# A change to a kernel

A Trainium2 kernel in raw Bass. Each change is traced through the code before it is run; then its result is given, and at the end why.

## The inputs

From the reference program:

~~~python
kernel_name = 'mk_xattn_seq_d4_seqx_r8_e28e34'
~~~

The reference program's inputs, by name, type and shape:

~~~text
x: float32 [128, 64, 128]
ctx_1024: float32 [128, 64, 128]
L0_xattn_Wq: float32 [128, 128]
L0_xattn_bq: float32 [128]
L0_xattn_Wk: float32 [128, 128]
L0_xattn_bk: float32 [128]
L0_xattn_Wv: float32 [128, 128]
L0_xattn_bv: float32 [128]
L0_xattn_Wo: float32 [128, 128]
L0_xattn_bo: float32 [128]
L0_xattn_ln1_g: float32 [128]
L0_xattn_ln1_b: float32 [128]
L0_xattn_W1: float32 [128, 512]
L0_xattn_b1: float32 [512]
L0_xattn_W2: float32 [512, 128]
L0_xattn_b2: float32 [128]
L0_xattn_ln2_g: float32 [128]
L0_xattn_ln2_b: float32 [128]
L1_xattn_Wq: float32 [128, 128]
L1_xattn_bq: float32 [128]
L1_xattn_Wk: float32 [128, 128]
L1_xattn_bk: float32 [128]
L1_xattn_Wv: float32 [128, 128]
L1_xattn_bv: float32 [128]
L1_xattn_Wo: float32 [128, 128]
L1_xattn_bo: float32 [128]
L1_xattn_W1: float32 [128, 512]
L1_xattn_b1: float32 [512]
L1_xattn_W2: float32 [512, 128]
L1_xattn_b2: float32 [128]
L2_xattn_Wt: float32 [128, 128]
L2_xattn_bt: float32 [128]
L2_xattn_Wv: float32 [128, 128]
L2_xattn_bv: float32 [128]
L2_xattn_Wg: float32 [128, 256]
L2_xattn_bg: float32 [128]
L2_xattn_gamma: float32 [128]
L2_xattn_beta: float32 [128]
L3_xattn_wq: float32 [128, 1024]
L3_xattn_wk: float32 [128, 1024]
L3_xattn_wv: float32 [128, 1024]
L3_xattn_wo: float32 [1024, 128]
L3_xattn_norm_w: float32 [128]
~~~

## The kernel

This version passes the check below. Parts that the changes do not touch are left out, as marked.

~~~python
from contextlib import ExitStack
import concourse.bass as bass
from concourse import mybir
F32 = mybir.dt.float32
F32R = mybir.dt.float32r
BF16 = mybir.dt.bfloat16
ALU = mybir.AluOpType
ACT = mybir.ActivationFunctionType
AX = mybir.AxisListType
P = 128
B, L = 128, 64
GB = 8
TOK = GB * L
CH = TOK // P
G = B // GB
FT = 4
PAIRS = 8
LN_EPS = 1e-5
RMS_EPS = 1e-6
SCALE8 = 8.0 ** -0.5
NBANK = 8
NSLOT = 4
NSLOT_T = 2
DEPTH = 4
VEC = {n: i for i, n in enumerate(
    ["bq0", "bk0", "bv0", "bo0", "ln1_g", "ln1_b", "b2_0", "ln2_g", "ln2_b",
     "bq1", "bk1", "bv1", "bo1", "b2_1", "bt", "bvis", "bg", "gamma", "beta", "norm_w"]
    + [f"b1_{l}_{j}" for l in range(2) for j in range(FT)])}
SQ = ["Wq0", "Wv0", "Wo0", "Wq1", "Wv1", "Wo1", "WtT", "WvisT", "WgtT", "WgvT"]
WCOL = {n: i * P for i, n in enumerate(SQ)}
_at = len(SQ) * P
for _n, _w in [("W1_0", 512), ("W2_0", 512), ("W1_1", 512), ("W2_1", 512), ("wo3", 1024)]:
    WCOL[_n] = _at
    _at += _w
WCOLS = _at
SPLIT = {"Wk0": 0, "Wk1": 128, "wk3": 256, "wv3": 1280, "wq3": 2304}
SPLIT_COLS = 3328
SQ_COLS, FIRST_SPLIT = len(SQ) * P, 2 * P
CCOL = {"ident": 0, "causal": 128, "m_sa": 192, "m_c": 196, "m_a": 200, "m_v": 202, "rows": 330}
CCOLS = 330 + 128
def order(phase):
    chain = [("load",)]
    for l in range(2):
        chain += [("q", l)] + [("k", 0), ("v", 0)] * (1 - l) + [("att", l, s) for s in range(GB + DEPTH)] \
            + [("attout", l)]
        if l == 0:
            chain += [("lnT", 0), ("lnZ", 0), ("lnF", 0)]
        chain += [("ffn", l)]
        if l == 0:
            chain += [("lnT", 1), ("lnZ", 1), ("lnF", 1)]
    chain += [("tp",), ("agree",), ("gate", 0), ("gate", 1), ("gate", 2), ("lnT", 2), ("lnZ", 2), ("lnF", 2)]
    early = {("pool",): ("att", 0, 4), ("vis",): ("att", 0, 8), ("gv",): ("att", 0, 11),
             ("v", 1): ("q", 1), ("k", 1): ("lnZ", 1)}
    for step, before in early.items():
        chain.insert(chain.index(before) + 1, step)
    finish = [("rms",)] + [("q3", p) for p in range(PAIRS)] + [("rms_rows",)] + [("att3", s) for s in range(GB + DEPTH)] \
        + [("out3", k) for k in range(CH)]
    finish_after = {("k", 0): 1, ("att", 0, 0): 1, ("att", 0, 1): 1, ("att", 0, 4): 1,
                    ("att", 0, 7): 6, ("vis",): 1, ("att", 0, 9): 1, ("att", 0, 10): 1, ("gv",): 1,
                    ("attout", 0): 1, ("lnT", 0): 1, ("lnZ", 0): 1, ("lnF", 0): 1, ("ffn", 0): 2,
                    ("lnT", 1): 1, ("lnZ", 1): 1, ("lnF", 1): 1, ("q", 1): 1, ("att", 1, 7): 1,
                    ("att", 1, 8): 1}
    kv = [("k3", p) for p in range(PAIRS)] + [("v3", b) for b in range(GB)]
    kv_after = {("att", 1, 11): 2, ("ffn", 1): 1, ("tp",): 1, ("agree",): 1, ("gate", 0): 3,
                ("gate", 1): 2, ("gate", 2): 2, ("lnT", 2): 1, ("lnZ", 2): 3}
    if phase == "last":
        return finish
    weave(chain, kv, kv_after)
    if phase == "body":
        weave(chain, finish, finish_after)
    return chain
def weave(steps, fillers, after):
    assert sum(after.values()) == len(fillers)
    fillers = list(fillers)
    for step, n in after.items():
        i = steps.index(step) + 1
        steps[i:i] = fillers[:n]
        del fillers[:n]
def tiles_of(step):
# ... lines 80 to 82 left out
    if kind in ("q", "k"):
        return [step]
    if kind == "v":
        return [("v", step[1], 0), ("v", step[1], 1)]
    if kind == "att":
        _, l, s = step
        return ([("S", l, s)] if s < GB else []) + ([("PT", l, s - 3)] if 0 <= s - 3 < GB else []) \
            + ([("O", l, (s - DEPTH) // 4)] if s >= DEPTH and (s - DEPTH) % 4 == 0 else [])
    if kind == "attout":
        return [("o", step[1])]
    if kind in ("lnT", "lnF"):
        return [step]
    if kind == "ffn":
        return [("h", step[1], j) for j in range(FT)] + [("f", step[1])]
# ... lines 97 to 139 left out
FINISH_TILES = ("q3", "rms_rows", "S3", "PT3", "O3", "y3")
BANKS = {"chain": (0, 1, 2, 3), "fill": (4, 5, 6), "values": (7,)}
def banks_for(tile):
    if tile[0] == "O":
        return "values"
    return "fill" if tile[0] in ("k3", "v3") or is_finish(tile) else "chain"
def is_finish(tile):
    return (tile if isinstance(tile, str) else tile[0]) in FINISH_TILES
class Signal:
    def __init__(self, sem, per_group):
        self.sem, self.per_group = sem, per_group
    def __call__(self, group, n):
        return self.sem, group * self.per_group + n
class Turn:
    ON_BANK, BANK = {}, {}
    TILES = {ph: [t for s in order(ph) for t in tiles_of(s)] for ph in ("first", "body", "last")}
    def __init__(self, phase, j=0):
        self.phase, self.j = phase, j
        self.chain = {"first": 0, "body": j + 1, "last": None}[phase]
        self.finish = {"first": None, "body": j, "last": G - 1}[phase]
        self.before = {"first": lambda b: 0,
                       "body": lambda b: self.uses("first", b) + j * self.uses("body", b),
                       "last": lambda b: self.uses("first", b) + (G - 1) * self.uses("body", b)}[phase]
    def bank_in(self, phase, tile):
        banks = BANKS[banks_for(tile)]
        tiles = [t for t in self.TILES[phase] if banks_for(t) == banks_for(tile)]
        return banks[(tiles.index(tile) - len(tiles)) % len(banks)]
    def on_bank(self, phase, b):
        if (phase, b) not in self.ON_BANK:
            self.ON_BANK[phase, b] = [t for t in self.TILES[phase] if self.bank_in(phase, t) == b]
        return self.ON_BANK[phase, b]
    def fillings(self, phase, b):
        return [t for t in self.on_bank(phase, b) if t[0] != "O"]
    def uses(self, phase, b):
        return len(self.fillings(phase, b))
    def bank(self, tile):
        if (self.phase, tile) not in self.BANK:
            self.BANK[self.phase, tile] = self.bank_in(self.phase, tile)
        return self.BANK[self.phase, tile]
    def filled(self, tile):
        b = self.bank(tile)
        return self.before(b) + self.fillings(self.phase, b).index(tile) + 1
    def previous(self, tile):
        b = self.bank(tile)
        tiles = self.on_bank(self.phase, b)
        i = tiles.index(tile)
        if i:
            old = tiles[i - 1]
            return old, self.finish if is_finish(old) else self.chain
        if self.phase == "first":
            return None, None
        old = self.on_bank("body", b)[-1]
        assert not is_finish(old) and old == self.on_bank("first", b)[-1]
        return old, self.finish
def xattn_sequence_kernel(nc, x, ctx_in, weights, split_weights, vectors, gamma_rows, beta_rows, constants, out):
    with ExitStack() as stack:
        def sb(name, shape, dt=F32):
            return stack.enter_context(nc.sbuf_tensor(name, shape, dt))
        def sem(name):
            return stack.enter_context(nc.semaphore(name))
# ... lines 200 to 203 left out
        cst = sb("cst", [P, CCOLS])
        ident_b = sb("ident_b", [P, P], BF16)
        causal_b = sb("causal_b", [P, L], BF16)
        gamma = sb("gamma", [P, P])
        beta = sb("beta", [P, P])
        ones = sb("ones", [P, P])
        bqm = sb("bqm", [P, 2, 4])
        bg_half = sb("bg_half", [P, 1])
        yn_scale = sb("yn_scale", [P, 2])
        half = sb("half", [P, CH])
        ln_eps = sb("ln_eps", [P, CH])
        rms_eps = sb("rms_eps", [P, CH])
        ident = cst[:, 0:P]
        def w(name, c0=0, n=P):
            return wt[:, WCOL[name] + c0:WCOL[name] + c0 + n]
        def w_split(name, c0=0, n=P):
            at = SPLIT[name] + c0
            return w_high[:, at:at + n], w_low[:, at:at + n]
        def v(name):
            return vec[:, VEC[name]:VEC[name] + 1]
        def c(name, k=0, n=1):
            return cst[:, CCOL[name] + k:CCOL[name] + k + n]
        x_in = sb("x_in", [P, CH, P])
        c_in = sb("c_in", [P, CH, P])
        xT = sb("xT", [P, TOK])
        cT = sb("cT", [P, TOK])
        c_high = sb("c_high", [P, TOK + L], F32R)
        c_low = sb("c_low", [P, TOK + L], F32R)
        Qm = sb("Qm", [P, GB, 4, L])
        Km = sb("Km", [P, GB, 4, L])
        Vm = sb("Vm", [P, GB, P])
        half_ctx = sb("half_ctx", [P, 2, 4, L])
        aT = sb("aT", [P, GB, L])
        fT = sb("fT", [P, TOK])
        x1T = sb("x1T", [P, TOK])
        x2T = sb("x2T", [P, TOK])
        hT = Km[:, :, :, :].rearrange("p b c k -> p (b c k)").rearrange("p (j n) -> p j n", j=FT)
        stats = sb("stats", [P, CH, 6])
        stats_wait = sb("stats_wait", [P, 1])
        mv = sb("mv", [P, CH, 2])
        var_eps = sb("var_eps", [P, CH])
        rstd = sb("rstd", [P, CH])
        table_scratch = sb("table_scratch", [P, 1])
        z = sb("z", [P, CH, P])
        pooled = sb("pooled", [P, GB])
        vis = sb("vis", [P, GB])
        gv = sb("gv", [P, GB])
        tpT, agree_in, route, gate = (
            Qm[:, :, :, :].rearrange("p b a q -> p (b a q)")[:, i * TOK:(i + 1) * TOK] for i in range(4))
        amax = sb("amax", [P, GB])
        asum = sb("asum", [P, GB])
        ainv = sb("ainv", [P, GB])
        gv_route = sb("gv_route", [P, GB])
        vis_route = sb("vis_route", [P, GB])
        y = sb("y", [P, CH, P])
# ... lines 259 to 269 left out
        psum = [stack.enter_context(nc.psum_tensor(f"bank{i}", [P, 512], F32)) for i in range(NBANK)]
        bank_filled = [sem(f"bank_filled{i}") for i in range(NBANK)]
        signals = {}
        def signal(name, per_group):
            signals[name] = Signal(sem(name), per_group)
            return signals[name]
# ... lines 276 to 279 left out
        cT_ready = signal("cT_ready", 1)
        c_high_ready = signal("c_high_ready", 1)
        c_low_ready = signal("c_low_ready", 1)
        qm_ready = signal("qm_ready", 2)
        km_ready = signal("km_ready", 2)
        vm_ready = signal("vm_ready", 4)
        pv_done = signal("pv_done", 16)
        half_ready = signal("half_ready", 4)
        ctx_half = signal("ctx_half", 4)
        f_ready = signal("f_ready", 5)
        h_ready = signal("h_ready", 2 * FT)
        stats_ready = signal("stats_ready", 3)
        mv_ready = signal("mv_ready", 3)
# ... lines 293 to 324 left out
        yn_low_ready = signal("yn_low_ready", 1)
        k3_ready = signal("k3_ready", 8)
        v3_ready = signal("v3_ready", 8)
        q3_ready = signal("q3_ready", 8)
        ctx3_ready = signal("ctx3_ready", 8)
        class Softmax:
            def __init__(self, tag, per_group):
                self.prob = sb("prob" + tag, [P, NSLOT, 8, L])
                self.probT = sb("probT" + tag, [P, NSLOT_T, CH, P])
                self.negmax = sb("negmax" + tag, [P, NSLOT, 8], BF16)
                self.sums = sb("sums" + tag, [P, NSLOT, 8])
                self.rinv = sb("rinv" + tag, [P, NSLOT, 8])
                self.max_ready = signal(f"max{tag}_ready", per_group)
                self.shifted = signal(f"shifted{tag}", per_group)
                self.exp_ready = signal(f"exp{tag}_ready", per_group)
                self.sum_ready = signal(f"sum{tag}_ready", per_group)
                self.rinv_ready = signal(f"rinv{tag}_ready", per_group)
                self.norm_ready = signal(f"norm{tag}_ready", per_group)
                self.probT_ready = signal(f"prob{tag}T_ready", per_group)
        softmax01 = Softmax("", 2 * GB)
        softmax3 = Softmax("3", GB)
        constants_loaded, squares_loaded, rest_loaded = (
            sem("constants_loaded"), sem("squares_loaded"), sem("rest_loaded"))
        split_first_loaded, split_rest_loaded = sem("split_first_loaded"), sem("split_rest_loaded")
        high_first, low_first, high_rest, low_rest = (
            sem("high_first"), sem("low_first"), sem("high_rest"), sem("low_rest"))
        constants_done, keys_cleared, values_cleared = (
            sem("constants_done"), sem("keys_cleared"), sem("values_cleared"))
        def emptied(turn, tile):
            old, group = turn.previous(tile)
            if old is None:
                return None
            name, n = read_by(old)
            return signals[name](group, n)
        def filled(turn, tile):
            return bank_filled[turn.bank(tile)], turn.filled(tile)
        def run(eng, steps):
            for s in order("first"):
                steps(Turn("first"), s)
            with nc.Fori(0, G - 1, engines=(eng.engine,), hint_back_edge=True) as j:
                turn = Turn("body", j)
                for s in order("body"):
                    steps(turn, s)
            for s in order("last"):
                steps(Turn("last"), s)
        block = stack.enter_context(nc.Block())
        @block.sync
        def _(sp):
            def load(group):
                rows = x[bass.ds(group * TOK, TOK), :].rearrange("(c p) f -> p c f", p=P)
                sp.dma_start(x_in[:, :, :], rows).then_inc(x_loaded.sem, 16)
                rows = ctx_in[bass.ds(group * TOK, TOK), :].rearrange("(c p) f -> p c f", p=P)
                sp.dma_start(c_in[:, :, :], rows).then_inc(x_loaded.sem, 16)
            def store(group):
                sp.wait_ge(*out_ready(group, 1))
                rows = out[bass.ds(group * TOK, TOK), :].rearrange("(c p) f -> p c f", p=P)
                sp.dma_start(rows, y[:, :, :]).then_inc(y_free.sem, 16)
            sp.dma_start(cst[:, :], constants).then_inc(constants_loaded, 16)
            load(0)
            sp.dma_start(vec[:, :], vectors).then_inc(constants_loaded, 16)
# ... lines 385 to 402 left out
        def _(pe):
            pe.wait_ge(constants_loaded, 16 * 2)
            def fill(turn, tile, last):
                last.then_inc(bank_filled[turn.bank(tile)], 1)
            def mm(o, lhsT, rhs, start=True, stop=True):
                return nc.tensor.matmul(o, lhsT, rhs, start=start, stop=stop, skip_group_check=True)
            def linear(turn, tile, wname, src, c0=0):
                if emptied(turn, tile):
                    pe.wait_ge(*emptied(turn, tile))
                o = psum[turn.bank(tile)]
                fill(turn, tile, mm(o[:, :], w(wname, c0), src))
            def split_mm(o, lhsT, rhs):
                mm(o, lhsT[0], rhs[0], stop=False)
                mm(o, lhsT[0], rhs[1], start=False, stop=False)
                return mm(o, lhsT[1], rhs[0], start=False)
            def split_linear(turn, tile, wname, src, c0=0):
                if emptied(turn, tile):
                    pe.wait_ge(*emptied(turn, tile))
                o = psum[turn.bank(tile)]
                fill(turn, tile, split_mm(o[:, :], w_split(wname, c0), src))
            def transpose4(turn, tile, src):
                if emptied(turn, tile):
                    pe.wait_ge(*emptied(turn, tile))
                o = psum[turn.bank(tile)]
                for k in range(CH):
                    last = nc.tensor.transpose(o[:, k * P:(k + 1) * P], src(k), ident)
                fill(turn, tile, last)
            def attention(turn, g, s, sm, n0, S_, PT_, scores, values):
                def shift(b):
                    o = psum[turn.bank((*S_, b))]
                    pe.wait_ge(*sm.max_ready(g, n0 + b + 1))
                    mm(o[:, :], ident_b[:, :], sm.negmax[:, b % NSLOT, :].unsqueeze(2).broadcast_to([P, 8, L]),
                       start=False).then_inc(sm.shifted.sem, 1)
                if s < GB and sm is softmax01:
                    scores(s)
                if 0 <= s - 1 < GB and sm is softmax01:
                    shift(s - 1)
                if 0 <= s - 3 < GB:
                    b = s - 3
                    pe.wait_ge(*sm.norm_ready(g, n0 + b + 1))
                    pr = sm.prob[:, b % NSLOT].rearrange("p c k -> p (c k)")
                    transpose4(turn, (*PT_, b), lambda k: pr[:, k * P:(k + 1) * P])
                if 0 <= s - 1 < GB and sm is softmax3:
                    shift(s - 1)
                if s >= DEPTH:
                    b = s - DEPTH
                    pe.wait_ge(*sm.probT_ready(g, n0 + b + 1))
                    values(b)
                if s < GB and sm is softmax3:
                    scores(s)
            def steps(turn, step):
# ... lines 454 to 474 left out
                elif kind == "v":
# ... lines 476 to 478 left out
                    for hf in range(2):
                        if emptied(turn, ("v", l, hf)):
                            pe.wait_ge(*emptied(turn, ("v", l, hf)))
                        o = psum[turn.bank(("v", l, hf))]
                        for i in range(4):
                            b = 4 * hf + i
                            for c2 in range(2):
                                last = mm(o[64 * c2:64 * c2 + 64, i * P:(i + 1) * P],
                                          cT[:, b * L:(b + 1) * L], w(f"Wv{l}"))
                        fill(turn, ("v", l, hf), last)
                elif kind == "att":
                    l, s = step[1], step[2]
                    def scores(b):
                        if b == 0 and l == 0 and turn.phase == "first":
                            pe.wait_ge(constants_done, 2)
                        if b == 0:
                            pe.wait_ge(*qm_ready(g, l + 1))
                            pe.wait_ge(*km_ready(g, l + 1))
                        tile = ("S", l, b)
                        if emptied(turn, tile):
                            pe.wait_ge(*emptied(turn, tile))
                        o = psum[turn.bank(tile)]
                        if l == 0:
                            mm(o[:, :], ident_b[:, :], causal_b[:, :].unsqueeze(1).broadcast_to([P, 8, L]),
                               stop=False)
                        for k in range(2):
                            last = mm(o[:, 256 * k:256 * (k + 1)],
                                      Qm[:, b, 2 * k:2 * k + 2, :].rearrange("p a q -> p (a q)"),
                                      Km[:, b, :, :].rearrange("p c k -> p (c k)"),
                                      start=(l == 1 and k == 0))
                        fill(turn, tile, last)
                    def values(b):
                        tile = ("O", l, b // 4)
                        if b == 0:
                            pe.wait_ge(*vm_ready(g, 2 * l + 2))
                        if b % 4 == 0 and emptied(turn, tile):
                            pe.wait_ge(*emptied(turn, tile))
                        o = psum[turn.bank(tile)]
                        for t in range(4):
                            last = mm(o[32 * t:32 * t + 32, (b % 4) * P:(b % 4 + 1) * P],
                                      Vm[:, b, 32 * t:32 * t + 32], softmax01.probT[:, b % NSLOT_T, t, :])
                        last.then_inc(pv_done.sem, 1)
                    attention(turn, g, s, softmax01, GB * l, ("S", l), ("PT", l), scores, values)
                elif kind == "attout":
                    l = step[1]
                    pe.wait_ge(*ctx_half(g, 2 * l + 2))
                    linear(turn, ("o", l), f"Wo{l}", aT[:, :, :].rearrange("p b q -> p (b q)"))
# ... lines 526 to 531 left out
                elif kind == "ffn":
# ... lines 533 to 541 left out
                    if emptied(turn, ("f", l)):
                        pe.wait_ge(*emptied(turn, ("f", l)))
                    o = psum[turn.bank(("f", l))]
                    for j in range(FT):
                        pe.wait_ge(*h_ready(g, FT * l + j + 1))
                        last = mm(o[:, :], w(f"W2_{l}", j * P), hT[:, j, :], start=(j == 0), stop=(j == FT - 1))
                    fill(turn, ("f", l), last)
                elif kind == "vis":
                    pe.wait_ge(*pooled_ready(g, 1))
                    if emptied(turn, "vis"):
                        pe.wait_ge(*emptied(turn, "vis"))
                    o = psum[turn.bank("vis")]
                    fill(turn, "vis", mm(o[:, 0:GB], w("WvisT"), pooled[:, :]))
                elif kind == "gv":
                    pe.wait_ge(*vis_ready(g, 1))
                    if emptied(turn, "gv"):
                        pe.wait_ge(*emptied(turn, "gv"))
                    o = psum[turn.bank("gv")]
                    fill(turn, "gv", mm(o[:, 0:GB], w("WgvT"), vis[:, :]))
# ... lines 561 to 563 left out
                elif kind == "agree":
# ... lines 565 to 567 left out
                    if emptied(turn, "ag"):
                        pe.wait_ge(*emptied(turn, "ag"))
                    o = psum[turn.bank("ag")]
                    fill(turn, "ag", mm(o[:, :], ones[:, :], agree_in[:, :]))
# ... lines 572 to 592 left out
                elif kind == "att3":
                    g3, s = turn.finish, step[1]
                    def scores3(b):
# ... lines 596 to 600 left out
                        if emptied(turn, tile):
                            pe.wait_ge(*emptied(turn, tile))
                        o = psum[turn.bank(tile)]
                        for t in range(4):
# ... lines 605 to 608 left out
                    def values3(b):
                        tile = ("O3", b)
                        if emptied(turn, tile):
                            pe.wait_ge(*emptied(turn, tile))
                        o = psum[turn.bank(tile)]
                        for t in (3, 2, 1, 0):
# ... lines 615 to 622 left out
                elif kind == "out3":
                    k = step[1]
                    if k == 0:
                        pe.wait_ge(*ctx3_ready(turn.finish, GB))
                        pe.wait_ge(*emptied(turn, "y3"))
                    o = psum[turn.bank("y3")]
                    for p in range(PAIRS):
# ... lines 630 to 636 left out
        def _(act):
            def split(columns, done):
                nc.scalar.activation(w_high[:, columns], w_stage[:, columns], ACT.Identity).then_inc(done, 1)
            def steps(turn, step):
                kind, g = step[0], turn.chain
                if kind == "load":
                    act.wait_ge(*filled(turn, "cT"))
                    o = psum[turn.bank("cT")]
                    nc.scalar.activation(c_high[:, 0:TOK], o[:, :], ACT.Identity)
                    nc.scalar.activation(c_high[:, TOK:TOK + L], o[:, 0:L], ACT.Identity)\
                        .then_inc(c_high_ready.sem, 1)
                elif kind == "q":
                    l = step[1]
                    if turn.phase == "first" and l == 0:
                        act.wait_ge(split_first_loaded, 16)
                        split(slice(0, FIRST_SPLIT), high_first)
                        act.wait_ge(constants_done, 2)
                    act.wait_ge(*filled(turn, step))
                    o = psum[turn.bank(step)]
                    for k in range(4):
                        last = nc.scalar.activation(Qm[:, :, k, :], o[:, :].rearrange("p (b q) -> p b q", b=GB),
                                                    ACT.Identity, bias=bqm[:, l, k:k + 1], scale=c("m_sa", k))
                    last.then_inc(qm_ready.sem, 1)
                    if turn.phase == "first" and l == 0:
                        act.wait_ge(split_rest_loaded, 16)
                        split(slice(FIRST_SPLIT, SPLIT_COLS), high_rest)
                elif kind in ("att", "att3"):
                    three = kind == "att3"
                    s = step[-1]
                    sm, grp, n0 = (softmax3, turn.finish, 0) if three else (softmax01, g, GB * step[1])
                    S_, PT_ = (("S3",), ("PT3",)) if three else (("S", step[1]), ("PT", step[1]))
                    if 0 <= s - 1 < GB:
                        b = s - 1
                        act.wait_ge(*sm.shifted(grp, n0 + b + 1))
                        if three and b == 0:
                            act.wait_ge(*rms_rows_ready(grp, 1))
                        o = psum[turn.bank((*S_, b))]
                        nc.scalar.activation(sm.prob[:, b % NSLOT].rearrange("p c k -> p (c k)"), o[:, :], ACT.Exp,
                                             scale=rms_rows[:, b:b + 1] if three else SCALE8).then_inc(sm.exp_ready.sem, 1)
                    if 0 <= s - 3 < GB:
                        b = s - 3
                        tile = (*PT_, b)
                        act.wait_ge(*filled(turn, tile))
                        if not three and n0 + b >= NSLOT_T:
                            act.wait_ge(*pv_done(grp, n0 + b + 1 - NSLOT_T))
                        o = psum[turn.bank(tile)]
                        nc.scalar.activation(sm.probT[:, b % NSLOT_T].rearrange("p t q -> p (t q)"), o[:, :],
                                             ACT.Identity).then_inc(sm.probT_ready.sem, 1)
                    if three and s >= DEPTH:
                        b = s - DEPTH
                        tile = ("O3", b)
                        act.wait_ge(*filled(turn, tile))
                        o = psum[turn.bank(tile)]
                        nc.scalar.activation(
# ... lines 691 to 693 left out
                elif kind == "lnF":
                    n = step[1]
                    if n < 2:
                        act.wait_ge(*filled(turn, step))
                        o = psum[turn.bank(step)]
                        dst = (x1T, x2T)[n]
                        nc.scalar.activation(dst[:, :], o[:, :], ACT.Identity, bias=v(f"ln{n + 1}_b"),
                                             scale=v(f"ln{n + 1}_g")).then_inc(ln_out.sem, 1)
                    else:
                        act.wait_ge(*yn_ready(g, 1))
                        nc.scalar.activation(yn_high[:, :], x2T[:, :], ACT.Identity).then_inc(yn_high_ready.sem, 1)
                elif kind == "rms":
                    act.wait_ge(*y_ready(turn.finish, 1))
                    for k in range(CH):
                        last = nc.scalar.activation(z[:, k, :], y[:, k, :], ACT.Square, scale=P ** -0.5,
                                                    accum_out=msum[:, k:k + 1])
                    last.then_inc(square_done.sem, 1)
                elif kind == "ffn":
                    l = step[1]
                    for j in range(FT):
                        tile = ("h", l, j)
                        act.wait_ge(*filled(turn, tile))
                        o = psum[turn.bank(tile)]
                        nc.scalar.activation(hT[:, j, :], o[:, :], ACT.Relu if l == 0 else ACT.Gelu_apprx_tanh,
                                             bias=v(f"b1_{l}_{j}")).then_inc(h_ready.sem, 1)
                    if l == 1:
                        nc.scalar.activation(table_scratch[:, :], half[:, 0:1], ACT.Exp)
                elif kind == "tp":
                    act.wait_ge(*filled(turn, "tp"))
                    o = psum[turn.bank("tp")]
                    nc.scalar.activation(tpT[:, :], o[:, :], ACT.Identity, bias=v("bt")).then_inc(tp_ready.sem, 1)
                elif kind == "gate" and step[1] == 0:
                    act.wait_ge(*centred(g, 1))
                    nc.scalar.activation(route[:, :], agree_in[:, :], ACT.Exp, scale=2.0)\
                        .then_inc(agree_exp.sem, 1)
                elif kind == "gate" and step[1] == 1:
                    act.wait_ge(*gate_b(g, 1))
                    nc.scalar.activation(gate[:, :], tpT[:, :], ACT.Tanh, bias=bg_half[:, 0:1], scale=0.5)\
                        .then_inc(gate_ready.sem, 1)
                elif kind == "q3":
                    p = step[1]
                    act.wait_ge(*filled(turn, step))
                    o = psum[turn.bank(step)]
                    last = nc.scalar.activation(Q3[:, p].rearrange("p b q -> p (b q)"), o[:, :], ACT.Identity)
# ... lines 738 to 752 left out
                elif kind == "v3":
                    b = step[1]
                    act.wait_ge(*filled(turn, step))
                    o = psum[turn.bank(step)]
                    for half_of in range(2):
# ... lines 758 to 763 left out
        def _(pool):
# ... lines 765 to 774 left out
            def steps(turn, step):
                kind, g = step[0], turn.chain
                if kind in ("att", "att3"):
# ... lines 778 to 781 left out
                    if 0 <= b < GB:
                        pool.wait_ge(*sm.rinv_ready(grp, n0 + b + 1))
                        pr = sm.prob[:, b % NSLOT]
                        ri = sm.rinv[:, b % NSLOT, :].unsqueeze(2).broadcast_to([P, 8, L])
                        nc.gpsimd.tensor_tensor(pr, pr, ri, ALU.mult).then_inc(sm.norm_ready.sem, 1)
                elif kind == "lnT":
                    n = step[1]
# ... lines 789 to 803 left out
        def _(dve):
            dve.memset(K3[:, 0:PAIRS // 2, :, :, :], 0.0).then_inc(keys_cleared, 1)
            dve.wait_ge(constants_loaded, 16 * 2)
            dve.tensor_copy(ident_b[:, :], ident)
            dve.tensor_copy(causal_b[:, :], c("causal", 0, L))
            for l in range(2):
                dve.tensor_scalar(bqm[:, l, :], c("m_sa", 0, 4), v(f"bq{l}"), None, ALU.mult)
            dve.tensor_scalar(yn_scale[:, :], vec[:, VEC["gamma"]:VEC["gamma"] + 2], v("norm_w"), None, ALU.mult)
            dve.tensor_scalar(bg_half[:, :], v("bg"), 0.5, None, ALU.mult).then_inc(constants_done, 1)
            def seqs(ap):
                return ap.rearrange("p (b q) -> p b q", b=GB)
            def over_tokens(ap):
                return ap[:, :].unsqueeze(2).broadcast_to([P, GB, L])
            def steps(turn, step):
# ... lines 818 to 830 left out
                        nc.vector.tensor_tensor(w_low[:, first], w_stage[:, first], w_high[:, first], ALU.subtract)\
                            .then_inc(low_first, 1)
                elif kind == "k":
                    l = step[1]
                    dve.wait_ge(*filled(turn, step))
                    o = psum[turn.bank(step)]
                    for k in range(4):
                        last = nc.vector.tensor_scalar(Km[:, :, k, :], seqs(o[:, :]), v(f"bk{l}"), c("m_c", k),
                                                       ALU.add, ALU.mult)
                    last.then_inc(km_ready.sem, 1)
                elif kind == "v":
                    l = step[1]
                    for hf in range(2):
                        dve.wait_ge(*filled(turn, ("v", l, hf)))
                        o = psum[turn.bank(("v", l, hf))]
                        last = nc.vector.tensor_tensor(
                            Vm[:, 4 * hf:4 * hf + 4, :], o[:, :].rearrange("p (b f) -> p b f", b=4),
                            c("m_v", 0, P).unsqueeze(1).broadcast_to([P, 4, P]), ALU.mult)
                        last.then_inc(vm_ready.sem, 1)
                elif kind in ("att", "att3"):
                    three = kind == "att3"
# ... lines 852 to 860 left out
                    if 0 <= s - 1 < GB:
                        b = s - 1
                        dve.wait_ge(*sm.exp_ready(grp, n0 + b + 1))
                        nc.vector.tensor_reduce(sm.sums[:, b % NSLOT, :], sm.prob[:, b % NSLOT], AX.X, ALU.add)\
                            .then_inc(sm.sum_ready.sem, 1)
                        dve.wait_ge(*sm.sum_ready(grp, n0 + b + 1))
                        if n0 + b >= NSLOT:
                            dve.wait_ge(*sm.norm_ready(grp, n0 + b + 1 - NSLOT))
                        nc.vector.reciprocal(sm.rinv[:, b % NSLOT, :], sm.sums[:, b % NSLOT, :])\
                            .then_inc(sm.rinv_ready.sem, 1)
                    if not three and s >= DEPTH and (s - DEPTH) % 4 == 3:
                        l, hf = step[1], (s - DEPTH) // 4
                        dve.wait_ge(*pv_done(g, n0 + 4 * hf + 4))
                        o = psum[turn.bank(("O", l, hf))][:, :].rearrange("p (b a q) -> p a b q", b=4, a=2)
                        q0 = 1 if l == 0 else 0
                        if l == 0:
                            nc.vector.memset(aT[:, 4 * hf:4 * hf + 4, 0:1], 0.0)
                        nc.vector.tensor_scalar(half_ctx[:, hf, :, q0:L], o[:, 0, :, q0:L], c("m_a", 0), v(f"bv{l}"),
                                                ALU.mult, ALU.add).then_inc(half_ready.sem, 1)
                        dve.wait_ge(*half_ready(g, 2 * l + hf + 1))
                        last = nc.vector.scalar_tensor_tensor(aT[:, 4 * hf:4 * hf + 4, q0:L], o[:, 1, :, q0:L],
                                                              c("m_a", 1), half_ctx[:, hf, :, q0:L], ALU.mult, ALU.add)
# ... lines 883 to 906 left out
                elif kind == "lnZ":
# ... lines 908 to 910 left out
                    nc.vector.tensor_tensor(z[:, :, :], z[:, :, :], rstd[:, :].unsqueeze(2).broadcast_to([P, CH, P]),
                                            ALU.mult).then_inc(z_ready.sem, 1)
                    if n == 2:
                        if turn.phase == "first":
# ... lines 915 to 978 left out
                elif kind == "gate" and step[1] == 1:
# ... lines 980 to 994 left out
                    o = psum[turn.bank("gp")]
                    nc.vector.tensor_tensor(tpT[:, :], o[:, :], fT[:, :], ALU.add).then_inc(gate_b.sem, 1)
                    dve.wait_ge(*vis_route_ready(g, 1))
                    nc.vector.tensor_tensor(seqs(route[:, :]), seqs(route[:, :]), over_tokens(vis_route), ALU.mult)\
# ... lines 999 to 1013 left out
def kernel(**inputs):
# ... lines 1015 to 1020 left out
    def rows_to_columns(m):
        n = m.shape[0] // P
        return m.reshape(n, P, m.shape[1]).transpose(1, 0, 2).reshape(P, -1)
# ... lines 1024 to 1036 left out
            "norm_w": l3("norm_w")}
    for l, b1 in enumerate((l0("b1"), l1("b1"))):
        for j in range(FT):
            vecs[f"b1_{l}_{j}"] = b1[j * P:(j + 1) * P]
    vectors = np.ascontiguousarray(np.stack([vecs[n] for n in VEC], axis=1))
    f = np.arange(P)
    t, am, c2 = f // 32, (f // 16) % 2, (f // 8) % 2
    q, k = np.arange(P)[:, None] % L, np.arange(L)[None, :]
    constants = np.zeros((P, CCOLS), np.float32)
    constants[:, 0:P] = np.eye(P)
    constants[:, CCOL["causal"]:CCOL["causal"] + L] = np.where((k < q) | (q == 0), 0.0, -1e30)
    for i in range(4):
        constants[:, CCOL["m_sa"] + i] = (t // 2 == i // 2) & (am == i % 2)
        constants[:, CCOL["m_c"] + i] = (t % 2 == i // 2) & (c2 == i % 2)
    for i in range(2):
        constants[:, CCOL["m_a"] + i] = am == i
    constants[:, CCOL["m_v"]:CCOL["m_v"] + P] = c2[None, :] == (np.arange(P) // L)[:, None]
    constants[:, CCOL["rows"]:CCOL["rows"] + P] = q == np.arange(P)[None, :] % L
    arrays = {"x": np.ascontiguousarray(a["x"]).reshape(B * L, P),
              "ctx": np.ascontiguousarray(a["ctx_1024"]).reshape(B * L, P),
              "weights": weights, "split_weights": split_weights, "vectors": vectors,
              "gamma": np.ascontiguousarray(np.broadcast_to(l2("gamma"), (P, P))),
# ... lines 1059 to 1061 left out
    args = [nc.dram_tensor("in_" + n, m.shape, mybir.dt.from_np(m.dtype), kind="ExternalInput").ap()
            for n, m in arrays.items()]
    args.append(nc.dram_tensor("out", (B * L, P), F32, kind="ExternalOutput").ap())
# ... lines 1065 to 1068 left out
~~~

## The check

Each version is built for the chip and then run in the instruction-level simulator with its race detector on. The run must end, and the outputs must be finite and agree with the reference within bounds. A version can fail by a data race, a semaphore race, a deadlock, NaN or inf, wrong values, a read of memory that it has not written, or a refusal by the build. The simulator fills memory that was never written with NaN and refuses most reads of bytes that still belong to an earlier tile.

## Change 1, to the kernel above

~~~diff
--- before.py
+++ after.py
@@ -21,6 +21,7 @@
 NBANK = 8
 NSLOT = 4
 NSLOT_T = 2
+NSLOT_T01 = 4
 DEPTH = 4
 VEC = {n: i for i, n in enumerate(
     ["bq0", "bk0", "bv0", "bo0", "ln1_g", "ln1_b", "b2_0", "ln2_g", "ln2_b",
@@ -36,7 +37,7 @@
 SPLIT = {"Wk0": 0, "Wk1": 128, "wk3": 256, "wv3": 1280, "wq3": 2304}
 SPLIT_COLS = 3328
 SQ_COLS, FIRST_SPLIT = len(SQ) * P, 2 * P
-CCOL = {"ident": 0, "causal": 128, "m_sa": 192, "m_c": 196, "m_a": 200, "m_v": 202, "rows": 330}
+CCOL = {"ident": 0, "causal": 128, "m_c": 196, "m_a": 200, "m_v": 202, "rows": 330}
 CCOLS = 330 + 128
 def order(phase):
     chain = [("load",)]
@@ -86,8 +87,8 @@
         return [("v", step[1], 0), ("v", step[1], 1)]
     if kind == "att":
         _, l, s = step
-        return ([("S", l, s)] if s < GB else []) + ([("PT", l, s - 3)] if 0 <= s - 3 < GB else []) \
-            + ([("O", l, (s - DEPTH) // 4)] if s >= DEPTH and (s - DEPTH) % 4 == 0 else [])
+        return ([("S", l, s), ("S", l, s + 1)] if s < GB and s % 2 == 0 else []) \
+            + ([("O", l, s // 4 - 1)] if s in (7, 11) else []) + ([("PT", l, s - 3)] if 0 <= s - 3 < GB else [])
     if kind == "attout":
         return [("o", step[1])]
     if kind in ("lnT", "lnF"):
@@ -207,7 +208,7 @@
         gamma = sb("gamma", [P, P])
         beta = sb("beta", [P, P])
         ones = sb("ones", [P, P])
-        bqm = sb("bqm", [P, 2, 4])
+        bqm = sb("bqm", [P, 2, 2])
         bg_half = sb("bg_half", [P, 1])
         yn_scale = sb("yn_scale", [P, 2])
         half = sb("half", [P, CH])
@@ -229,15 +230,17 @@
         cT = sb("cT", [P, TOK])
         c_high = sb("c_high", [P, TOK + L], F32R)
         c_low = sb("c_low", [P, TOK + L], F32R)
-        Qm = sb("Qm", [P, GB, 4, L])
-        Km = sb("Km", [P, GB, 4, L])
+        q_room = sb("q_room", [P, 4 * TOK])
+        k_room = sb("k_room", [P, 4 * TOK])
+        Qm = q_room[:, 0:2 * TOK].rearrange("p (b a q) -> p b a q", b=GB, a=2)
+        Km = k_room[:, 0:2 * TOK].rearrange("p (b c k) -> p b c k", b=GB, c=2)
         Vm = sb("Vm", [P, GB, P])
         half_ctx = sb("half_ctx", [P, 2, 4, L])
         aT = sb("aT", [P, GB, L])
         fT = sb("fT", [P, TOK])
         x1T = sb("x1T", [P, TOK])
         x2T = sb("x2T", [P, TOK])
-        hT = Km[:, :, :, :].rearrange("p b c k -> p (b c k)").rearrange("p (j n) -> p j n", j=FT)
+        hT = k_room[:, :].rearrange("p (j n) -> p j n", j=FT)
         stats = sb("stats", [P, CH, 6])
         stats_wait = sb("stats_wait", [P, 1])
         mv = sb("mv", [P, CH, 2])
@@ -248,8 +251,7 @@
         pooled = sb("pooled", [P, GB])
         vis = sb("vis", [P, GB])
         gv = sb("gv", [P, GB])
-        tpT, agree_in, route, gate = (
-            Qm[:, :, :, :].rearrange("p b a q -> p (b a q)")[:, i * TOK:(i + 1) * TOK] for i in range(4))
+        tpT, agree_in, route, gate = (q_room[:, i * TOK:(i + 1) * TOK] for i in range(4))
         amax = sb("amax", [P, GB])
         asum = sb("asum", [P, GB])
         ainv = sb("ainv", [P, GB])
@@ -283,7 +285,7 @@
         qm_ready = signal("qm_ready", 2)
         km_ready = signal("km_ready", 2)
         vm_ready = signal("vm_ready", 4)
-        pv_done = signal("pv_done", 16)
+        pv_done = signal("pv_done", 4)
         half_ready = signal("half_ready", 4)
         ctx_half = signal("ctx_half", 4)
         f_ready = signal("f_ready", 5)
@@ -328,9 +330,10 @@
         q3_ready = signal("q3_ready", 8)
         ctx3_ready = signal("ctx3_ready", 8)
         class Softmax:
-            def __init__(self, tag, per_group):
+            def __init__(self, tag, per_group, slots_T):
                 self.prob = sb("prob" + tag, [P, NSLOT, 8, L])
-                self.probT = sb("probT" + tag, [P, NSLOT_T, CH, P])
+                self.slots_T = slots_T
+                self.probT = sb("probT" + tag, [P, slots_T, CH, P])
                 self.negmax = sb("negmax" + tag, [P, NSLOT, 8], BF16)
                 self.sums = sb("sums" + tag, [P, NSLOT, 8])
                 self.rinv = sb("rinv" + tag, [P, NSLOT, 8])
@@ -341,8 +344,8 @@
                 self.rinv_ready = signal(f"rinv{tag}_ready", per_group)
                 self.norm_ready = signal(f"norm{tag}_ready", per_group)
                 self.probT_ready = signal(f"prob{tag}T_ready", per_group)
-        softmax01 = Softmax("", 2 * GB)
-        softmax3 = Softmax("3", GB)
+        softmax01 = Softmax("", 2 * GB, NSLOT_T01)
+        softmax3 = Softmax("3", GB, NSLOT_T)
         constants_loaded, squares_loaded, rest_loaded = (
             sem("constants_loaded"), sem("squares_loaded"), sem("rest_loaded"))
         split_first_loaded, split_rest_loaded = sem("split_first_loaded"), sem("split_rest_loaded")
@@ -433,10 +436,13 @@
                     pe.wait_ge(*sm.max_ready(g, n0 + b + 1))
                     mm(o[:, :], ident_b[:, :], sm.negmax[:, b % NSLOT, :].unsqueeze(2).broadcast_to([P, 8, L]),
                        start=False).then_inc(sm.shifted.sem, 1)
-                if s < GB and sm is softmax01:
+                if s < GB and s % 2 == 0 and sm is softmax01:
                     scores(s)
                 if 0 <= s - 1 < GB and sm is softmax01:
                     shift(s - 1)
+                if s in (7, 11) and sm is softmax01:
+                    pe.wait_ge(*sm.probT_ready(g, n0 + s - 3))
+                    values(s // 4 - 1)
                 if 0 <= s - 3 < GB:
                     b = s - 3
                     pe.wait_ge(*sm.norm_ready(g, n0 + b + 1))
@@ -444,7 +450,7 @@
                     transpose4(turn, (*PT_, b), lambda k: pr[:, k * P:(k + 1) * P])
                 if 0 <= s - 1 < GB and sm is softmax3:
                     shift(s - 1)
-                if s >= DEPTH:
+                if s >= DEPTH and sm is softmax3:
                     b = s - DEPTH
                     pe.wait_ge(*sm.probT_ready(g, n0 + b + 1))
                     values(b)
@@ -488,35 +494,40 @@
                         fill(turn, ("v", l, hf), last)
                 elif kind == "att":
                     l, s = step[1], step[2]
-                    def scores(b):
-                        if b == 0 and l == 0 and turn.phase == "first":
+                    def scores(u):
+                        if u == 0 and l == 0 and turn.phase == "first":
                             pe.wait_ge(constants_done, 2)
-                        if b == 0:
+                        if u == 0:
                             pe.wait_ge(*qm_ready(g, l + 1))
                             pe.wait_ge(*km_ready(g, l + 1))
-                        tile = ("S", l, b)
+                        pair = (u, u + 1)
+                        o = [psum[turn.bank(("S", l, n))] for n in pair]
+                        for i, n in enumerate(pair):
+                            if emptied(turn, ("S", l, n)):
+                                pe.wait_ge(*emptied(turn, ("S", l, n)))
+                            if l == 0:
+                                mm(o[i][:, :], ident_b[:, :], causal_b[:, :].unsqueeze(1).broadcast_to([P, 8, L]),
+                                   stop=False)
+                        for j in range(4):
+                            b = 4 * (u // 4) + j
+                            for i, n in enumerate(pair):
+                                t = slice(32 * (n % 4), 32 * (n % 4) + 32)
+                                last = mm(o[i][:, j * P:(j + 1) * P], Qm[t, b].rearrange("p a q -> p (a q)"),
+                                          Km[t, b].rearrange("p c k -> p (c k)"), start=(l == 1 and j == 0))
+                                if j == 3:
+                                    fill(turn, ("S", l, n), last)
+                    def values(c):
+                        tile = ("O", l, c)
+                        if c == 0:
+                            pe.wait_ge(*vm_ready(g, 2 * l + 2))
                         if emptied(turn, tile):
                             pe.wait_ge(*emptied(turn, tile))
                         o = psum[turn.bank(tile)]
-                        if l == 0:
-                            mm(o[:, :], ident_b[:, :], causal_b[:, :].unsqueeze(1).broadcast_to([P, 8, L]),
-                               stop=False)
-                        for k in range(2):
-                            last = mm(o[:, 256 * k:256 * (k + 1)],
-                                      Qm[:, b, 2 * k:2 * k + 2, :].rearrange("p a q -> p (a q)"),
-                                      Km[:, b, :, :].rearrange("p c k -> p (c k)"),
-                                      start=(l == 1 and k == 0))
-                        fill(turn, tile, last)
-                    def values(b):
-                        tile = ("O", l, b // 4)
-                        if b == 0:
-                            pe.wait_ge(*vm_ready(g, 2 * l + 2))
-                        if b % 4 == 0 and emptied(turn, tile):
-                            pe.wait_ge(*emptied(turn, tile))
-                        o = psum[turn.bank(tile)]
-                        for t in range(4):
-                            last = mm(o[32 * t:32 * t + 32, (b % 4) * P:(b % 4 + 1) * P],
-                                      Vm[:, b, 32 * t:32 * t + 32], softmax01.probT[:, b % NSLOT_T, t, :])
+                        for j in range(4):
+                            for t in range(4):
+                                last = mm(o[32 * t:32 * t + 32, j * P:(j + 1) * P],
+                                          Vm[:, 4 * c + j, 32 * t:32 * t + 32],
+                                          softmax01.probT[:, t, j, :])
                         last.then_inc(pv_done.sem, 1)
                     attention(turn, g, s, softmax01, GB * l, ("S", l), ("PT", l), scores, values)
                 elif kind == "attout":
@@ -653,9 +664,9 @@
                         act.wait_ge(constants_done, 2)
                     act.wait_ge(*filled(turn, step))
                     o = psum[turn.bank(step)]
-                    for k in range(4):
+                    for k in range(2):
                         last = nc.scalar.activation(Qm[:, :, k, :], o[:, :].rearrange("p (b q) -> p b q", b=GB),
-                                                    ACT.Identity, bias=bqm[:, l, k:k + 1], scale=c("m_sa", k))
+                                                    ACT.Identity, bias=bqm[:, l, k:k + 1], scale=c("m_a", k))
                     last.then_inc(qm_ready.sem, 1)
                     if turn.phase == "first" and l == 0:
                         act.wait_ge(split_rest_loaded, 16)
@@ -677,10 +688,10 @@
                         b = s - 3
                         tile = (*PT_, b)
                         act.wait_ge(*filled(turn, tile))
-                        if not three and n0 + b >= NSLOT_T:
-                            act.wait_ge(*pv_done(grp, n0 + b + 1 - NSLOT_T))
+                        if not three and n0 + b >= NSLOT_T01:
+                            act.wait_ge(*pv_done(grp, (n0 + b) // 4))
                         o = psum[turn.bank(tile)]
-                        nc.scalar.activation(sm.probT[:, b % NSLOT_T].rearrange("p t q -> p (t q)"), o[:, :],
+                        nc.scalar.activation(sm.probT[:, b % sm.slots_T].rearrange("p t q -> p (t q)"), o[:, :],
                                              ACT.Identity).then_inc(sm.probT_ready.sem, 1)
                     if three and s >= DEPTH:
                         b = s - DEPTH
@@ -807,7 +818,7 @@
             dve.tensor_copy(ident_b[:, :], ident)
             dve.tensor_copy(causal_b[:, :], c("causal", 0, L))
             for l in range(2):
-                dve.tensor_scalar(bqm[:, l, :], c("m_sa", 0, 4), v(f"bq{l}"), None, ALU.mult)
+                dve.tensor_scalar(bqm[:, l, :], c("m_a", 0, 2), v(f"bq{l}"), None, ALU.mult)
             dve.tensor_scalar(yn_scale[:, :], vec[:, VEC["gamma"]:VEC["gamma"] + 2], v("norm_w"), None, ALU.mult)
             dve.tensor_scalar(bg_half[:, :], v("bg"), 0.5, None, ALU.mult).then_inc(constants_done, 1)
             def seqs(ap):
@@ -834,7 +845,7 @@
                     l = step[1]
                     dve.wait_ge(*filled(turn, step))
                     o = psum[turn.bank(step)]
-                    for k in range(4):
+                    for k in range(2):
                         last = nc.vector.tensor_scalar(Km[:, :, k, :], seqs(o[:, :]), v(f"bk{l}"), c("m_c", k),
                                                        ALU.add, ALU.mult)
                     last.then_inc(km_ready.sem, 1)
@@ -868,9 +879,9 @@
                             dve.wait_ge(*sm.norm_ready(grp, n0 + b + 1 - NSLOT))
                         nc.vector.reciprocal(sm.rinv[:, b % NSLOT, :], sm.sums[:, b % NSLOT, :])\
                             .then_inc(sm.rinv_ready.sem, 1)
-                    if not three and s >= DEPTH and (s - DEPTH) % 4 == 3:
-                        l, hf = step[1], (s - DEPTH) // 4
-                        dve.wait_ge(*pv_done(g, n0 + 4 * hf + 4))
+                    if not three and s in (7, 11):
+                        l, hf = step[1], s // 4 - 1
+                        dve.wait_ge(*pv_done(g, 2 * l + hf + 1))
                         o = psum[turn.bank(("O", l, hf))][:, :].rearrange("p (b a q) -> p a b q", b=4, a=2)
                         q0 = 1 if l == 0 else 0
                         if l == 0:
@@ -1040,15 +1051,13 @@
             vecs[f"b1_{l}_{j}"] = b1[j * P:(j + 1) * P]
     vectors = np.ascontiguousarray(np.stack([vecs[n] for n in VEC], axis=1))
     f = np.arange(P)
-    t, am, c2 = f // 32, (f // 16) % 2, (f // 8) % 2
+    am, c2 = (f // 16) % 2, (f // 8) % 2
     q, k = np.arange(P)[:, None] % L, np.arange(L)[None, :]
     constants = np.zeros((P, CCOLS), np.float32)
     constants[:, 0:P] = np.eye(P)
     constants[:, CCOL["causal"]:CCOL["causal"] + L] = np.where((k < q) | (q == 0), 0.0, -1e30)
-    for i in range(4):
-        constants[:, CCOL["m_sa"] + i] = (t // 2 == i // 2) & (am == i % 2)
-        constants[:, CCOL["m_c"] + i] = (t % 2 == i // 2) & (c2 == i % 2)
     for i in range(2):
+        constants[:, CCOL["m_c"] + i] = c2 == i
         constants[:, CCOL["m_a"] + i] = am == i
     constants[:, CCOL["m_v"]:CCOL["m_v"] + P] = c2[None, :] == (np.arange(P) // L)[:, None]
     constants[:, CCOL["rows"]:CCOL["rows"] + P] = q == np.arange(P)[None, :] % L
~~~

### Trace

1. Diff, in order.
- `NSLOT_T01 = 4` added; `m_sa` dropped from `CCOL`.
- `tiles_of("att")`: an even s lists S(s) and S(s+1); O moves to s = 7 and 11; PT(s-3) comes last.
- `bqm` becomes [P,2,2]; `q_room` and `k_room` are 4*TOK wide, with `Qm` and `Km` in their first halves; `hT` covers `k_room`, and `tpT, agree_in, route, gate` cover `q_room`.
- `pv_done` goes from 16 to 4 per group; `probT` of softmax01 goes from 2 to 4 slots.
- PE `attention`: scores on even s, values at s = 7 and 11 ahead of the transposes; the old `values(b)` branch is kept for softmax3.
- PE `scores(u)` fills two PSUM tiles from 32-partition slices; `values(c)` does 16 matmuls with one increment.
- ACT: two `Qm` writes with `m_a`; a `pv_done` wait per four units; slot `b % sm.slots_T`.
- DVE: `bqm` from `m_a`, two `Km` writes, context at s in (7, 11) on `pv_done` 2l+hf+1.
- Host: `m_c` is now `c2 == i`; `t` is removed.

2. Score operands. For unit n, `t = slice(32*(n%4), ...)`, b = 4*(u//4)+j. `Qm[t, b]` is 32 partitions by (a q) = 2*64 = 128 columns; `Km[t, b]` is 32 by 128. Output `o[i][:, j*P:(j+1)*P]` is 128x128, so four j fill 512 fp32, one 2 KiB bank. Start partitions 0/32/64/96 are the row positions the Trainium skill's TensorE page allows. Rows are (a q), so `causal_b` with q = p % 64 still applies. Legal and consistent.

3. Do the accumulate flags hold? For l = 0 the mask matmul starts the group over the whole bank and all j use start=False, so they add. For l = 1 only j = 0 starts, clearing the bits of the bank; j = 1..3 meet clear bits and overwrite, as the skill's PSUM page says. The shift then adds. Row tiles n and n+1 alternate, but `o[0]` and `o[1]` are consecutive chain tiles and therefore different banks; within one filling a bank sees only one 32-row tile plus full-height matmuls.

4. Values. At s = 7 PE waits `probT_ready` n0+4, which covers units 0..3, and reads `probT[:, t, j, :]` with slot t = unit % 4. At s = 11 it waits n0+8. Could ACT overwrite a slot early? Unit 4 is written at ACT s = 7 after `pv_done(grp, (n0+4)//4)` = 1, which values(0) increments ahead of PT4 on PE. For l = 1, b = 0: (8+0)//4 = 2, values(1) of layer 0. DVE waits 2l+hf+1: 1, 2, 3, 4 per group, matching `per_group` 4. Closed.

5. Rooms. `Qm`'s two writes cover a = 0, 1 completely, and `Km`'s cover c = 0, 1. `hT` is written by ACT in "ffn" after the attention steps; Km for layer 1 is written at ("k",1), inserted after ("lnZ",1), which follows ffn 0. SBUF growth is 2 slots * 2048 B = 4 KiB for `probT`; the total cannot be formed since allocations are left out. Other users of `m_sa` in hidden lines cannot be checked; every printed one is changed.

6. Bank order under the new `tiles_of`. Chain tiles rotate over banks 0..3 (`(tiles.index(tile) - len(tiles)) % len(banks)`), so tiles four apart share a bank; "O" uses bank 7 and k3, v3 and finish tiles use 4..6. Layer 1 attention has no other chain step inserted into it. Its list is:
S0, S1 (s=0); S2, S3 (s=2); PT0 (s=3); S4, S5, PT1 (s=4); PT2 (s=5); S6, S7, PT3 (s=6); PT4 (s=7); and so on.
Indices: S0 0, S1 1, S2 2, S3 3, PT0 4, S4 5, S5 6, PT1 7, PT2 8, S6 9, S7 10, PT3 11.

7. Does each fill's wait have its producer ahead of it on PE?
- PT0 follows S0: exp(0) after shift(0) at PE s = 1. Good.
- S4 follows S1: exp(1) after shift(1), PE s = 2. Good at s = 4.
- S5 follows S2: shift(2) at PE s = 3. Good.
- PT1 follows S3: shift(3) at PE s = 4, which stands before the transpose in that step. Good.
- PT2 follows PT0: `probT_ready`, ACT s = 3. Good.
- S6 follows S4: shift(4) at PE s = 5. Good at s = 6.
- S7 follows S5: index 10 against 6. shift(5) is issued at PE s = 6.

8. The order within PE s = 6 is:
`if s < GB and s % 2 == 0 and sm is softmax01: scores(s)` and then `shift(s - 1)`, that is scores(6) and then shift(5). scores(6) itself runs `pe.wait_ge(*emptied(turn, ("S", l, 7)))` for i = 1 before any score matmul of the pair's second tile. The tile before S7 in that bank is S5.

9. Which signal frees S5? `read_by` is left out. The printed readers of an S bank end with ACT's `nc.scalar.activation(sm.prob[...], o[:, :], ACT.Exp, ...)`, which increments `exp_ready`; a signal earlier than that would let the bank be overwritten before exp reads it. ACT runs that exp only after `act.wait_ge(*sm.shifted(grp, n0 + b + 1))`, with b = 5. `shifted` is incremented only by PE's `shift(5)`, sitting behind the blocked wait in the same PE stream. PE waits on ACT and ACT waits on PE.

10. Could an extra tile in layer 0 avoid it? ("pool",) is inserted after ("att",0,4), and whether it has a tile is in hidden lines. Without one, the list equals step 6 and S7 again follows S5. With one, the list reads S5, PT1, pool, PT2, S6, so S6 follows S5 and waits on exp(5) in the same scores(6) call. Either way the wait precedes shift(5). In the first phase layer 0 reaches it before any output.

11. Did the old order have this cycle? Formerly one S per s: S0, S1, S2, S3, PT0, S4, PT1, S5, PT2, S6, PT3, S7. S7 then followed S5 only through tile PT1..: index of S7 is 11, four back is 7, S5, but scores(7) came at s = 7, after shift(5) at s = 6. Pulling S7 forward to s = 6 is what puts its wait ahead of the shift.

12. Weighing. Operands, accumulation, slots and `pv_done` counts close. The cycle of steps 8 to 10 holds on every schedule, since PE executes its waits in program order, and it comes in the first group's layer 0. The only unseen line is `read_by`, and the printed readers leave `exp_ready` as its plausible value. The forecast is a deadlock in the first attention block.

Verdict before the run: it deadlocks (chance of passing: 4 in 100).

### Result

The version deadlocked.

~~~text
DeadlockException: Deadlock detected!
simulate(): machine quiescent with 57 timeline(s) still parked — deadlock:
  core 0 I-1880: parked on SemWait { wait: SyncWait { sync_type: semaphore, id: 163, ant_name: Some("shifted"), wait_mode: sem_ge_imm, wait_value: Some(6), wait_reg: None }, receive_overhead_ns: 8 }
  core 0 I-209: parked on SemWait { wait: SyncWait { sync_type: semaphore, id: 164, ant_name: Some("exp_ready"), wait_mode: sem_ge_imm, wait_value: Some(6), wait_reg: None }, receive_overhead_ns: 29 }
[cut]
~~~

## Trying a fix

Steps 8 and 9 found it. The printed lines, the rest being cut, park one timeline on `shifted` at 6, the count `shift(5)` supplies, and another on `exp_ready` at 6, for S5. The repair must issue `shift(s - 1)` before `scores(s)`, keeping the paired scores.

~~~diff
--- before.py
+++ after.py
@@ -437,8 +437,8 @@
                     mm(o[:, :], ident_b[:, :], sm.negmax[:, b % NSLOT, :].unsqueeze(2).broadcast_to([P, 8, L]),
                        start=False).then_inc(sm.shifted.sem, 1)
+                if 0 <= s - 1 < GB and sm is softmax01:
+                    shift(s - 1)
                 if s < GB and s % 2 == 0 and sm is softmax01:
                     scores(s)
-                if 0 <= s - 1 < GB and sm is softmax01:
-                    shift(s - 1)
                 if s in (7, 11) and sm is softmax01:
                     pe.wait_ge(*sm.probT_ready(g, n0 + s - 3))
~~~

At s = 6, `shift(5)` now precedes the wait for S5, so `exp_ready` can reach 6. Its own input, the maximum of unit 5, needs only S5, filled at s = 4. No fill changes places, so tile lists and bank counts stay as they are. PT1 after S3 and PT5 after S6 also have their shifts first. The remaining risk is a race or wrong values in later attention, `pv_done` counts or left-out lines, which the deadlock hid; the printed lines show none. Chance of passing: 86 in 100.

The patched version passed the check.

The run confirms the deadlock gone and the check passed; the patched version was not run on a chip. The patch cures the fault and keeps the paired scores. It gives up issuing `scores(s)` ahead of the `max_ready` wait at s = 2 and 4 too, where only s = 6 needs it; `shift` could go first at s = 6 alone. The forecast's "needs only S5" is a guess at DVE's left-out lines.

## Why change 1 failed

The rule comes from the code: a wait must not precede, in its own engine's stream, an instruction that its signal depends on. The earlier kernel was protected because `scores(7)` stood at s = 7, after `shift(5)` at s = 6. By the code a chip would hang too; the Trainium skill's page on hangs names unsatisfiable semaphore waits as a cause.

The trace in hindsight. The forecast was right. Steps 6, 8 and 9 decided it, and their indices hold, as do step 11's old indices 7 and 11, step 4's `pv_done` values and step 5's 4 KiB.

Step 12's "The only unseen line is `read_by`" is false: step 10 also met the tile of "pool" unseen, though both its cases end on `exp_ready` for S5. Step 11's "only through tile PT1" is false as well: its own indices 7 and 11 put S5 directly before S7 in the bank.

Step 9 rested on `read_by`, left out; the message fits its guess, but its `exp_ready` line names no engine, and DVE's sum of unit 5 waits for the same count. The patch, which changes only the order on PE, bears the guess out. The parked value 6 settles that layer 0 of group 0 stops first. Step 5's hidden users of `m_sa` were no obstacle, since the patched version passed. So did steps 2 to 4's score operands, flags and slots, which the deadlock had kept from running to the end.

To carry over. When a change fills PSUM tiles in pairs or earlier in a step, find for each tile the former user of its bank, and check that every instruction of the same engine that this user's reader waits on, directly or through other engines, is issued before the wait for the bank.
